# A change to a kernel

A Trainium2 kernel in raw Bass. Each change is traced through the code before it is run; then its result is given, and at the end why.

## The inputs

From the reference program:

~~~python
kernel_name = 'mk_seq_postln_d2_jaxref_r8_1966e7'
~~~

The reference program's inputs, by name, type and shape:

~~~text
L0_attn_x: float32 [16, 256, 128]
L0_attn_wq: float32 [128, 128]
L0_attn_wk: float32 [128, 128]
L0_attn_wv: float32 [128, 128]
L0_attn_wo: float32 [128, 128]
L0_ffn_Wfc_s: float32 [128, 512]
L0_ffn_bfc_s: float32 [512]
L0_ffn_Wproj_s: float32 [512, 128]
L0_ffn_bproj_s: float32 [128]
L0_ffn_Wr: float32 [128, 8]
L0_ffn_Wfc: float32 [8, 128, 512]
L0_ffn_bfc: float32 [8, 512]
L0_ffn_Wproj: float32 [8, 512, 128]
L0_ffn_bproj: float32 [8, 128]
L1_attn_Wq: float32 [128, 1024]
L1_attn_bq: float32 [1024]
L1_attn_Wk: float32 [128, 1024]
L1_attn_bk: float32 [1024]
L1_attn_Wv: float32 [128, 1024]
L1_attn_bv: float32 [1024]
L1_attn_Wo: float32 [1024, 128]
L1_attn_bo: float32 [128]
L1_ffn_ln_gamma: float32 [128]
L1_ffn_ln_beta: float32 [128]
L1_ffn_fc1_q: int32 [128, 512]
L1_ffn_fc1_scales: float32 [1, 512]
L1_ffn_fc1_bias: float32 [512]
L1_ffn_fc2_q: int32 [512, 128]
L1_ffn_fc2_scales: float32 [4, 128]
L1_ffn_fc2_bias: float32 [128]
~~~

## The kernel

This version passes the check below. Parts that the changes do not touch are left out, as marked.

~~~python
from contextlib import ExitStack
import numpy as np
import concourse.bass as bass
from concourse import mybir
F32 = mybir.dt.float32
BF16 = mybir.dt.bfloat16
F16 = mybir.dt.float16
U32 = mybir.dt.uint32
F32R = mybir.dt.float32r
I32 = mybir.dt.int32
ALU = mybir.AluOpType
ACT = mybir.ActivationFunctionType
# ... lines 13 to 15 left out
B, S = 16, 256
N = B * S
NT = N // P
TPB = S // P
# ... lines 20 to 25 left out
NE, HID = 8, 512
EXP = NE + 1
HC = HID // P
H1, DH1 = 16, 64
BLK = 512
# ... lines 31 to 34 left out
UNITS = 12
# ... lines 36 to 45 left out
FRONT = 6
# ... lines 47 to 50 left out
class Batch:
    def __init__(self, quad, rem, of=4, total=B):
        self.quad, self.rem, self.of, self.total = quad, rem, of, total
    def plus(self, k):
        r = self.rem + k
        return Batch(self.quad + r // self.of, r % self.of, self.of, self.total)
    def count(self, per, k=0):
        return self.quad * (self.of * per) + (self.rem * per + k)
    def fixed(self):
        return isinstance(self.quad, int)
    def index(self):
        return self.of * self.quad + self.rem if self.fixed() else None
    def valid(self):
        return not self.fixed() or 0 <= self.index() < self.total
# ... lines 65 to 75 left out
def over_sequences(eng, first, step, end=B + 1):
    for b in range(first, 2):
        step(Batch(b // 4, b % 4))
    loops = (B - 4) // 4
    with eng.Fori(0, loops) as i:
        for r in range(4):
            step(Batch(i, 2 + r).plus(0))
    for b in range(2 + 4 * loops, end):
        step(Batch(b // 4, b % 4))
AHEAD = 4
LATER = {0: 8, 10: 4, 11: 5, 12: 6, 13: 7}
def over_heads(eng, step):
    for b in range(-AHEAD, 2):
        step(Batch(b // 4, b % 4))
    loops = (B - AHEAD - 2) // 4
    with eng.Fori(0, loops) as i:
        for r in range(4):
            step(Batch(i, 2 + r).plus(0))
    for b in range(2 + 4 * loops, B):
        step(Batch(b // 4, b % 4))
# ... lines 96 to 102 left out
def over_pairs(eng, step):
# ... lines 104 to 106 left out
    with eng.Fori(0, loops) as i:
        for k in range(2, 4):
            step(Batch(i, 0, 2, NBLK).plus(k))
    for n in range(2 + 2 * loops, NBLK + 1):
        step(block4(n))
def block4(n):
    return Batch(n // 2, n % 2, 2, NBLK)
def expert(k):
    return (k + 1) % EXP
def build(nc, t):
    ctx = ExitStack()
    with ctx:
# ... lines 119 to 122 left out
        bank = [ctx.enter_context(nc.psum_tensor(f"bank{i}", [P, 512], F32)) for i in range(8)]
        X = sb("X", [P, NT, D])
# ... lines 125 to 224 left out
        beat = sb("beat", [P, UNITS + 1])
        xn = sb("xn", [P, TBK, D])
        with ExitStack() as stage1:
# ... lines 228 to 230 left out
            ET = sb1("ET", [P, UNITS, 512])
            w1 = sb1("w1", [P, EXP, HID])
        with ExitStack() as stage2:
# ... lines 234 to 244 left out
            spare = sb2("spare", [P, 8192 + UNITS * 512 - ARENA2 - 2 * BLK - EXP * HID - 4 * P - HID - ROUTED * TCOLS // 2])
# ... lines 246 to 249 left out
        ET3 = sb("ET3", [P, UNITS, 512])
# ... lines 251 to 257 left out
        probs, ge, wt, sel1, sel2, prb2 = (piece2(NT * NE).rearrange("p (n e) -> p n e", e=NE) for _ in range(6))
# ... lines 259 to 261 left out
        before = piece2(NE * (NT + 1)).rearrange("p (e n) -> p e n", e=NE)
# ... lines 263 to 273 left out
        hidS = pieceH(2 * HC * BLK).rearrange("p (r c t) -> p r c t", r=2, c=HC)
# ... lines 275 to 329 left out
        exp_done = sem("exp_done")
# ... lines 331 to 334 left out
        av_copied = sem("av_copied")
# ... lines 336 to 339 left out
        ln_step = sem("ln_step")
# ... lines 341 to 346 left out
        route_ready = sem("route_ready")
        gate_step = sem("gate_step")
        gate_exp = sem("gate_exp")
        sup_ready = sem("sup_ready")
        sgelu_done = sem("sgelu_done")
        sdown_ready = sem("sdown_ready")
        sacc_done = sem("sacc_done")
        chosen_ready = sem("chosen_ready")
        ranked = sem("ranked")
        slot_step = sem("slot_step")
        lanes_done = sem("lanes_done")
        ids_ready = sem("ids_ready")
        idx_ready = sem("idx_ready")
        tab_ready = sem("tab_ready")
        bias_in = sem("bias_in")
        bpart_step = sem("bpart_step")
        bscr_out = sem("bscr_out")
        brow_in = sem("brow_in")
        table_in = sem("table_in")
        shared_zeroed = sem("shared_zeroed")
        spread_in = sem("spread_in")
        t_xtr = sem("t_xtr")
        t_split = sem("t_split")
        t_up = sem("t_up")
        t_gelu = sem("t_gelu")
        t_tr = sem("t_tr")
        t_hT = sem("t_hT")
        t_down = sem("t_down")
        y_done = sem("y_done")
        c_idx = sem("c_idx")
        c_step = sem("c_step")
        c_rstd = sem("c_rstd")
        c_xn = sem("c_xn")
        c_kept = sem("c_kept")
        c_xT = sem("c_xT")
        c_copied = sem("c_copied")
        x1_out = [sem(f"x1_out{i}") for i in range(4)]
        xs_in = [sem(f"xs_in{i}") for i in range(4)]
        y_out = [sem(f"y_out{i}") for i in range(3)]
        yg_in = [sem(f"yg_in{i}") for i in range(2)]
        xt3_done = sem("xt3_done")
        w_coarse = sem("w_coarse")
        w1_split = sem("w1_split")
        w1_fined = sem("w1_fined")
        xp_done = sem("xp_done")
        w_fine = sem("w_fine")
        wv_fine = sem("wv_fine")
        ones_step = sem("ones_step")
        p3_ready = sem("p3_ready")
        relu_done = sem("relu_done")
        v3_done = sem("v3_done")
        s3_ready = sem("s3_ready")
        s3_taken = sem("s3_taken")
        num_ready = sem("num_ready")
        num_copied = sem("num_copied")
        att3_done = sem("att3_done")
        o3_ready = sem("o3_ready")
        ln3_step = sem("ln3_step")
        rstd3_step = sem("rstd3_step")
        xn3_done = sem("xn3_done")
        fq_in = sem("fq_in")
        deq_step = sem("deq_step")
        pre_step = sem("pre_step")
        prstd_step = sem("prstd_step")
        h_done = sem("h_done")
        bias_step = sem("bias_step")
        base_step = sem("base_step")
        hT_ready = sem("hT_ready")
        hT_copied = sem("hT_copied")
        hT_fine = sem("hT_fine")
        beta_step = sem("beta_step")
        up4_ready = sem("up4_ready")
        silu_done = sem("silu_done")
        down4_ready = sem("down4_ready")
# ... lines 421 to 426 stand in the diff
            def load_block(now):
                b = now.plus(AHEAD + 2)
                if now.fixed() and now.index() < 0:
                    wait(sp, vp_done, b.index() - 3)
                else:
                    sp.wait_ge(sc_ready, now.count(UNITS, UNITS))
                if not b.valid():
                    return
                at = b.count(S)
                src = t["xT"][:, at:at + S] if b.fixed() else t["xT"][:, bass.ds(at, S)]
                sp.dma_start(xb[:, b.rem, :], src).then_inc(xb_in[b.rem], 16)
            sp.dma_start(a0[:, :, :], t["a0"]).then_inc(a0_in, 16)
            load_block(Batch(-2, 2))
            sp.dma_start(rope[:, :, :], t["rope"]).then_inc(rope_in, 16)
            load_block(Batch(-2, 3))
            for dst, name in ((wr, "wr"), (rank, "rank")):
                sp.dma_start(dst[:, :], t[name]).then_inc(wr_in, 16)
            sp.dma_start(brem[:, 0, :], t["ball"]).then_inc(wr_in, 16)
            for dst, name in ((identb, "identb"), (maskb, "maskb"), (identf, "identf")):
                sp.dma_start(dst[:, :], t[name]).then_inc(w_in, 16)
            for lo in (0, 64):
                sp.dma_start(stack[lo + KST:lo + KST + NS, :, 1, :, :].rearrange("p r h t -> p r (h t)"),
                             t["ones"]).then_inc(w_in, 16)
            def step(b):
                nxt, n = b.plus(1), b.plus(AHEAD)
                if nxt.valid():
                    slot = nxt.rem % 2
                    sp.wait_ge(nmt_copied, nxt.count(1, 1))
                    sp.dma_start(maxscr[slot].rearrange("s h t -> (s h) t"),
                                 nmt[0:NS * H0, slot, :]).then_inc(max_out, 16)
                    sp.wait_ge(max_out, nxt.count(16, 16))
                    for q in range(2):
                        row = 64 * q + KST
                        sp.dma_start(stack[row:row + NS, nxt.rem, 0, :, :].rearrange("p (g h) t -> p g (h t)", g=2),
                                     maxscr[slot].rearrange("s (g q h) t -> q s g (h t)", g=2, q=2)[q]
                                     ).then_inc(max_in[nxt.rem], 16)
                if n.valid():
                    slot = n.rem % 2
                    sp.wait_ge(part_step, n.count(3, 3))
                    sp.dma_start(scr[slot].rearrange("i d h t -> (d h) i t"), parts[:, :, :]).then_inc(scr_out, 16)
                    load_block(b)
                    sp.wait_ge(scr_out, n.count(16, 16))
                    for q in range(2):
                        row = 64 * q
                        for m in (3, 2, 1):
                            src = bass.AP(scr.tensor, slot * 2 * NS * DK0 * ROW + q * ROW // 2,
                                          [[ROW, m * DK0], [(2 * NS - m) * DK0 * ROW, 2], [1, ROW // 2]])
                            sp.dma_start(stack[row:row + m * DK0, n.rem, :, :, :].rearrange("p k h t -> p k (h t)"),
                                         src).then_inc(stack_in[n.rem], 16)
                            row += m * DK0
            over_heads(sp, step)
            for dst, name in ((bq, "bq"), (bk, "bk"), (dtab, "dtab"), (fb1, "fb1"), (fs1, "fs1"), (gam, "gam"), (bet, "bet")):
                sp.dma_start(dst[:, :], t[name]).then_inc(w3_in, 16)
            sp.dma_start(wo[:, :, :], t["wo"].rearrange("(c p) n -> p c n", p=P)).then_inc(w3_in, 16)
            for dst, name in ((bv, "bv"), (bo, "bo"), (fb2, "fb2")):
                sp.dma_start(dst[:, :], t[name].partition_broadcast(P)).then_inc(w3_in, 16)
            sp.dma_start(sumb[:, :, :], t["sumb"]).then_inc(bias_in, 16)
            sp.dma_start(moec[:, :], t["moec"]).then_inc(bias_in, 16)
            sp.wait_ge(bpart_step, 5)
            sp.dma_start(bscr.rearrange("s (p n) -> p s n", p=P), bparts[:, :, :]).then_inc(bscr_out, 16)
            sp.wait_ge(bscr_out, 16)
            sp.dma_start(brow[0:NS, :], bscr).then_inc(brow_in, 16)
            sp.wait_ge(shared_zeroed, 1)
            sp.dma_start(shared_row[0:NS, :], bscr[:, NE * (HID + D):]).then_inc(brow_in, 16)
            sp.wait_ge(sc_ready, UNITS * B)
            sp.wait_ge(max_ready, UNITS * B)
            sp.wait_ge(av_ready, 4 * B)
            sp.dma_start(table, t["table"]).then_inc(table_in, 16)
            sp.dma_start(number, t["number"]).then_inc(table_in, 16)
# ... lines 496 to 528 left out
        def _(pe):
# ... lines 530 to 554 left out
            def max_pair(b, p):
                first = max_bank(b, p)
# ... lines 557 to 560 left out
                wait(pe, max_taken, b.count(UNITS, 2 * p - (2 if early(b) else 0)))
# ... lines 562 to 568 left out
                for n in range(len(heads)):
                    for side in range(2):
                        rows, hp = head_rows(pair[side][n], KST)
                        nc.tensor.matmul(bank[first + side][:, n * keys:(n + 1) * keys],
                                         stack[rows, b.rem, 0, hp, q0:q0 + P], stack[rows, b.rem, 1, hp, 0:keys],
                                         start=(n == 0), stop=False, skip_group_check=True)
                for side in range(2):
                    diag = bank[first + side][:, :].rearrange("p (h k) -> p h k", k=keys)[:, :, keys - P:keys]
                    nc.tensor.matmul(diag, identb[:, :], maskb[:, None, :].to_broadcast([P, len(heads), P]),
                                     start=False, stop=True, skip_group_check=True).then_inc(max_ready, 1)
            def score_pair(b, p):
                if p == 0:
                    pe.wait_ge(max_in[b.rem], (b.quad + 1) * 32)
                    if b.fixed() and b.index() == 0:
                        pe.wait_ge(max_taken, 2 * UNITS)
                wait(pe, exp_done, b.count(UNITS, 2 * p))
# ... lines 585 to 599 left out
            def weigh_values(b, g):
                pe.wait_ge(sel_done, b.count(UNITS, 6 * (g // 2) + 5 + g % 2))
                if g == 0:
                    pe.wait_ge(v_copied, b.count(1, 1))
                if g % 2 == 0:
                    wait(pe, av_copied, b.count(2, g // 2 - 1))
                out = bank[4 + g // 2][:, (g % 2) * S:(g % 2 + 1) * S]
                v = V0[:, b.rem]
                for r in range(HG):
                    h = HG * g + r
                    q = slice(VW * r, VW * (r + 1))
                    nc.tensor.matmul(out[q, :], v[:, 0, h, :], ET[:, 3 * g + r // 2, (r % 2) * S:(r % 2 + 1) * S],
                                     start=(g % 2 == 0), stop=False, skip_group_check=True)
                for r in range(HG):
                    h = HG * g + r
                    q = slice(VW * r, VW * (r + 1))
                    last = nc.tensor.matmul(out[q, P:S], v[:, 1, h, :], ET[:, 3 * g + 2, r * P:(r + 1) * P],
                                            start=False, stop=True, skip_group_check=True)
                last.then_inc(av_ready, 1)
            def transpose_values(b, a):
                pe.wait_ge(av_copied, b.count(2, a + 1))
                if a == 0:
                    pe.wait_ge(rope_read, b.plus(5).count(2, 2) if b.plus(5).valid() else 2 * B)
                else:
                    pe.wait_ge(v_copied, b.plus(4).count(1, 1) if b.plus(4).valid() else B)
                    if not b.plus(2).valid():
                        pe.wait_ge(ln_step, b.count(5, -4))
                for g in range(2):
                    for i in range(TPB):
                        at = (i * 2 + g) * P
                        last = nc.tensor.transpose(bank[7 - a][:, at:at + P],
                                                   av0[:, a, g * S + i * P:g * S + (i + 1) * P], identf[:, :])
                last.then_inc(avT_ready, 1)
            def transpose_max(b):
                pe.wait_ge(nm_step, b.count(4, 4))
                wait(pe, ln_step, b.count(5, -14))
# ... lines 636 to 642 left out
            def transpose_att(b):
                pe.wait_ge(att_done, b.count(2, 2))
                wait(pe, xT_copied, b.count(1, 0))
                for i in range(TPB):
                    last = nc.tensor.transpose(bank[7][:, i * P:(i + 1) * P], att0[:, i, :], identf[:, :])
                last.then_inc(attT_ready, 1)
            def out_project(b):
                pe.wait_ge(attT_copied, b.count(1, 1))
                for i in range(TPB):
                    last = nc.tensor.matmul(bank[6][:, i * D:(i + 1) * D], attT0[:, i * P:(i + 1) * P], a0[:, 5, :],
                                            start=True, stop=True)
                last.then_inc(wo_ready, 1)
            def transpose_norm(b):
                pe.wait_ge(xn_done, b.count(1, 1))
                if b.plus(1).valid():
                    pe.wait_ge(att_done, b.count(2, 3))
                else:
                    pe.wait_ge(attT_copied, B)
                for i in range(TPB):
                    last = nc.tensor.transpose(bank[7][:, i * P:(i + 1) * P], xn[:, i, :], identf[:, :])
                last.then_inc(xT_ready, 1)
            def route(first, end):
                if first == 0:
                    pe.wait_ge(wr_in, 48)
                    pe.wait_ge(max_taken, B * UNITS)
                pe.wait_ge(xT_copied, -(-end // TPB))
                for i in range(first, end):
                    last = nc.tensor.matmul(bank[2][:, i * NE:(i + 1) * NE], XT[:, i * P:(i + 1) * P], wr[:, :],
                                            start=True, stop=True)
                return last
            def keep_on(ps, count):
                unit = identb[:, None, :].to_broadcast([P, 4, P])
                for _ in range(count):
                    nc.tensor.matmul(ps[:, :].rearrange("p (r n) -> p r n", r=4), identb[:, :], unit, start=True, stop=True)
            def step(b):
                now, nxt, nxt2, prev, prev2 = b, b.plus(1), b.plus(2), b.plus(-1), b.plus(-2)
                values, n = b.plus(AHEAD - 1), b.plus(AHEAD)
                if b.fixed() and b.index() in (-2, -1):
                    pe.wait_ge(w_in, 80)
                    keep_on(bank[5], 36 if b.index() == -2 else 8)
                if b.fixed() and b.index() == B - 2:
                    pe.wait_ge(max_taken, B * UNITS)
                for p in range(UNITS // 2):
                    if b.fixed() and b.index() >= B - 2:
                        keep_on(bank[3], 2)
                    if now.valid():
                        score_pair(now, p)
                    if nxt2.valid():
                        max_pair(nxt2, p)
                    if p == 0:
                        if nxt.valid():
                            transpose_max(nxt)
                        if prev.valid():
                            weigh_values(prev, 2)
                            weigh_values(prev, 3)
                    if p == 1 and n.valid():
                        project(n)
                    if p == 2:
                        if values.valid():
                            project_values(values)
                        if prev.valid():
                            transpose_values(prev, 0)
                    if p == 3 and prev.valid():
                        transpose_values(prev, 1)
                    if p == 4:
                        if prev2.valid():
                            transpose_norm(prev2)
                        if now.valid():
                            weigh_values(now, 0)
                    if p == 5:
                        if prev.valid():
                            transpose_att(prev)
                        if now.valid():
                            weigh_values(now, 1)
                        if prev.valid():
                            out_project(prev)
                    if b.fixed() and b.index() == B - 1:
                        early = NT - 4 * TPB
# ... lines 721 to 741 stand in the diff
                pe.wait_ge(xp_done, 2 * n + 2)
                if n == 0:
                    pe.wait_ge(w1_fined, 1)
                if n == FRONT:
                    pe.wait_ge(t_gelu, TILES)
                    pe.wait_ge(t_hT, TILES)
                    pe.wait_ge(y_done, TILES)
# ... lines 749 to 761 stand in the diff
                if n == 0:
                    pe.wait_ge(brow_in, 32)
                for i in range(TBK):
                    out = shared_bank(n)[:, i * D:(i + 1) * D]
                    nc.tensor.matmul(out, ones_b[:, :], shared_row, start=True, stop=False,
                                     skip_group_check=True)
                    for c in range(HC):
                        last = nc.tensor.matmul(out, hidS[:, n % 2, c, i * P:(i + 1) * P], w2[:, NE, c, :],
                                                start=False, stop=(c == HC - 1), skip_group_check=True)
                last.then_inc(sdown_ready, 1)
            def rank_tokens():
                pe.wait_ge(bias_in, 32)
                pe.wait_ge(chosen_ready, 1)
                for k in range(2):
                    last = nc.tensor.matmul(bank[7][:, k * NT * NE:(k + 1) * NT * NE], sumb[:, k, :], chosen,
                                            start=True, stop=True)
                last.then_inc(ranked, 1)
            def list_tokens(q):
                pe.wait_ge(lanes_done, q + 1)
                for k in range(PER):
                    last = nc.tensor.matmul(bank[6][:, 0:TCOLS], at_lane[:, q, :, k], at_tile[:, q, :, k],
                                            start=(q + k == 0), stop=(q * PER + k == ROUTED - 1))
                last.then_inc(ids_ready, 1)
            def turn_rows(k):
                pe.wait_ge(xs_in[k % 4], 16 * (k // 4 + 1))
                wait(pe, t_split, 2 * (k - 1))
                nc.tensor.transpose(bank[4 + k % 2][:, 0:P], xs[:, k % 4, :], identf[:, :]).then_inc(t_xtr, 1)
            chosen_expert = {}
            def expert_up(k):
                chosen_expert[k] = e = pe.value_load(tab[0:1, k:k + 1], min_val=0, max_val=NE - 1)
                pe.wait_ge(t_split, 2 * k + 2)
                wait(pe, t_gelu, k - 1)
                out = bank[k % 2][:, :]
                nc.tensor.matmul(out, ones_b[:, :], brow[:, bass.ds(e * HID, HID)], start=True, stop=False)
                for n, (v, u) in enumerate(PRODUCTS):
                    last = nc.tensor.matmul(out, xsT[:, k % 2, u, :],
                                            w1p[v][:, bass.ds(e, 1), :].rearrange("p o n -> p (o n)"),
                                            start=False, stop=(n == 2))
                last.then_inc(t_up, 1)
            def turn_hidden(k):
                pe.wait_ge(t_gelu, k + 1)
                wait(pe, t_hT, k - 1)
                for c in range(HC):
                    last = nc.tensor.transpose(bank[2 + k % 2][:, c * P:(c + 1) * P],
                                               hidt[:, k % 2, c * P:(c + 1) * P], identf[:, :])
                last.then_inc(t_tr, 1)
            def expert_down(k):
                e = chosen_expert.pop(k)
                pe.wait_ge(t_hT, k + 1)
                wait(pe, y_done, k - 1)
                out = bank[6 + k % 2][:, 0:D]
                nc.tensor.matmul(out, ones_b[:, :], brow[:, bass.ds(e * D + NE * HID, D)], start=True, stop=False,
                                 skip_group_check=True)
                for c in range(HC):
                    last = nc.tensor.matmul(out, hidT[:, k % 2, c * P:(c + 1) * P],
                                            w2[:, bass.ds(e, 1), c, :].rearrange("p o d -> p (o d)"),
# ... lines 818 to 824 stand in the diff
                    shared_down(n)
                    if n == 0:
                        rank_tokens()
                    if n == LIST:
                        for q in range(CHUNKS):
                            list_tokens(q)
            shared(0, FRONT)
            pe.wait_ge(sacc_done, FRONT)
            pe.wait_ge(w1_fined, EXP)
            pe.wait_ge(tab_ready, 1)
            turn_rows(0)
            turn_rows(1)
            expert_up(0)
            for k in range(TILES):
                if k + 1 < TILES:
                    expert_up(k + 1)
                if k + 2 < TILES:
                    turn_rows(k + 2)
                turn_hidden(k)
                if k > 0:
                    expert_down(k - 1)
            expert_down(TILES - 1)
            shared(FRONT, NBLK)
            def transpose_sum(b):
                pe.wait_ge(c_xn, b.count(1, 1))
                if not b.fixed() or b.index() >= 2:
                    pe.wait_ge(num_copied, b.count(HG, -2 * HG + 2))
                for i in range(TPB):
                    last = nc.tensor.transpose(bank[4][:, i * P:(i + 1) * P], xn[:, i, :], identf[:, :])
                last.then_inc(c_xT, 1)
            def turn_beta():
                pe.wait_ge(sacc_done, NBLK)
                pe.wait_ge(w3_in, 14 * 16)
                pe.wait_ge(deq_step, 4)
                for c in range(HC):
                    last = nc.tensor.matmul(bank[7][:, c:c + 1], f1[:, c * P:(c + 1) * P].bitcast(F32), bet[:, :],
                                            start=True, stop=True)
                last.then_inc(beta_step, 1)
            pe.wait_ge(y_done, TILES)
            def project3(b, j):
                if j == 0:
                    pe.wait_ge(xt3_done, b.count(2, 2))
                if j < 10:
                    wait(pe, relu_done, b.count(16, 2 * (j - 1)) if j >= 2 else 0)
                if j < 2:
                    wait(pe, v3_done, b.count(4, -1 + j))
                if j >= 10:
                    pe.wait_ge(v3_done, b.count(4, j - 9))
                ps = bank[j % 2]
                x = xt3[:, b.rem % 2]
                if j < 8:
                    for k in range(2):
                        for n, (v, u) in enumerate(PRODUCTS):
                            last = nc.tensor.matmul(ps[:, k * S:(k + 1) * S], wqkv[v][:, k, j * P:(j + 1) * P],
                                                    x[:, u, :], start=(n == 0), stop=(n == 2))
                else:
                    if b.fixed() and b.index() == 0 and j == 8:
                        pe.wait_ge(wv_fine, 1)
                    i, half = divmod(j - 8, 2)
                    for n, (v, u) in enumerate(PRODUCTS):
                        last = nc.tensor.matmul(ps[:, :], x[:, u, i * P:(i + 1) * P],
                                                wqkv[v][:, 2, half * 512:(half + 1) * 512], start=(n == 0), stop=(n == 2))
                last.then_inc(p3_ready, 1)
            def scores3(b, i):
                half, _, u, pairs = unit3(2 * i)
                pe.wait_ge(relu_done, b.count(16, 2 * pairs[-1] + 2))
                wait(pe, s3_taken, b.count(UNITS, 2 * i))
                k0 = P if u == 2 else 0
                n_q = S - k0
# ... lines 894 to 900 left out
            def weigh3(b, g):
                pe.wait_ge(s3_taken, b.count(UNITS, 6 * (g // 2) + 6))
# ... lines 903 to 941 left out
            def cosformer(b, beside={}):
                nxt, prev = b.plus(1), b.plus(-1)
                for i in range(UNITS // 2):
# ... lines 945 to 965 left out
            cosformer(Batch(-1, 2))
# ... lines 967 to 969 left out
            cosformer(Batch(-1, 3))
# ... lines 971 to 1001 left out
            last_b = Batch(0, B - 1).plus(0)
# ... lines 1003 to 1027 left out
        def _(dve):
# ... lines 1029 to 1039 left out
            def pass_on():
                nc.vector.tensor_copy(beat[:, UNITS:UNITS + 1], mhalf[:, 0:1])
# ... lines 1042 to 1047 left out
            def take_max(b, i):
                g, u = paired(i)
                dve.wait_ge(max_ready, b.count(UNITS, i + 1))
# ... lines 1051 to 1058 left out
            def split_max(b):
                dve.wait_ge(max_taken, b.count(UNITS, UNITS))
# ... lines 1061 to 1079 left out
            def residual(b):
# ... lines 1081 to 1084 left out
                nc.vector.tensor_tensor(yres[:, 0:TPB, :], bank[6][:, 0:TPB * D].rearrange("p (t d) -> p t d", d=D),
                                        x, op=ALU.add).then_inc(ln_step, 1)
            def statistics(b):
                dve.wait_ge(ln_step, b.count(5, 1))
                for i in range(TPB):
                    nc.vector.bn_stats(bst[:, i, :], yres[:, i, :]).then_inc(ln_step, 1)
            def aggregate(b):
                dve.wait_ge(ln_step, b.count(5, 3))
                pass_on()
                for i in range(TPB):
                    nc.vector.bn_aggr(mv[:, i, :], bst[:, i, :]).then_inc(ln_step, 1)
# ... lines 1096 to 1103 left out
            def step(b):
                nxt2, prev, prev2, n = b.plus(2), b.plus(-1), b.plus(-2), b.plus(AHEAD)
                for p in range(UNITS // 2):
# ... lines 1107 to 1124 left out
            def gated(ins):
                steps[0] += 1
                ins.then_inc(gate_step, 1)
                dve.wait_ge(gate_step, steps[0])
# ... lines 1129 to 1132 left out
            dve.wait_ge(sc_ready, UNITS * B)
            dve.wait_ge(max_ready, UNITS * B)
            last_b = Batch(0, B - 1).plus(0)
            apply_norm(Batch(0, B - 2).plus(0))
# ... lines 1137 to 1142 left out
            dve.wait_ge(route_ready, 1)
            gated(nc.vector.tensor_reduce(gmax, logits, axis=AX.X, op=ALU.max))
            gated(nc.vector.tensor_tensor(probs, logits, every(gmax), op=ALU.subtract))
            dve.wait_ge(gate_exp, 1)
            gated(nc.vector.tensor_reduce(gsum, prb2, axis=AX.X, op=ALU.add))
            gated(nc.vector.reciprocal(grec, gsum))
            gated(nc.vector.tensor_tensor(probs, prb2, every(grec), op=ALU.mult))
            for p, top, wm, sel in ((probs, top1, wmax, sel1), (prb2, top2, wmax2, sel2)):
# ... lines 1151 to 1155 left out
                if sel is sel1:
                    gated(nc.vector.scalar_tensor_tensor(prb2, sel1, -4.0, probs, op0=ALU.mult, op1=ALU.add))
# ... lines 1158 to 1163 left out
            def shared_sum(n):
# ... lines 1165 to 1168 left out
                nc.vector.tensor_tensor(x, bank[(4 if n < FRONT else 6) + n % 2][:, :]
# ... lines 1170 to 1229 left out
            for n in range(LIST + 1, FRONT):
# ... lines 1231 to 1291 left out
            def add_bias3(b, u):
                dve.wait_ge(p3_ready, b.count(UNITS, u + 9))
# ... lines 1294 to 1299 left out
            def weight3(b, j):
                dve.wait_ge(s3_ready, b.count(UNITS, j + 1))
# ... lines 1302 to 1377 left out
            def cosformer(b):
                nxt, prev, prev2 = b.plus(1), b.plus(-1), b.plus(-2)
                for j in range(UNITS):
# ... lines 1381 to 1405 left out
            cosformer(Batch(-1, 2))
            for n in range(FRONT, NBLK):
# ... lines 1408 to 1435 left out
            last_b = Batch(0, B - 1).plus(0)
# ... lines 1437 to 1483 left out
        def _(act):
# ... lines 1485 to 1491 left out
            def load_expert(e):
                if isinstance(e, int):
                    n = expert(e) - 1
                    first, second = (t["w1s"], t["w2s"]) if n < 0 else (t["w1"][n], t["w2"][n])
                    act.dma_start(w1[:, e, :], first).then_inc(w1_in, 16)
# ... lines 1497 to 1513 left out
            def exponentials(b, i):
                g, u = paired(i)
                act.wait_ge(sc_ready, b.count(UNITS, i + 1))
                if u == 0:
                    wait(act, av_ready, b.count(4, g - 3))
                nc.scalar.activation(ET[:, 3 * g + u, :], bank[i % 2][:, :], ACT.Exp, scale=DK0 ** -0.5).then_inc(exp_done, 1)
            def copy_values(b):
                act.wait_ge(vp_done, b.count(1, 1))
                wait(act, av_ready, b.count(4, -12))
                nc.scalar.activation(V0[:, b.rem, :, :, 0:DK0],
                                     bank[6][:, 0:TPB * D].rearrange("p (t h d) -> p t h d", t=TPB, d=DK0),
                                     ACT.Copy).then_inc(v_copied, 1)
            def first_part(b):
                act.wait_ge(rope_step, b.count(1, 1))
                wait(act, scr_out, b.count(16, 0))
                nc.scalar.activation(part(0), qk[:, :, :], ACT.Copy).then_inc(part1, 1)
            def copy_av(b, a):
                act.wait_ge(av_ready, b.count(4, 2 * a + 2))
                wait(act, avT_ready, b.count(2, a - 1))
                nc.scalar.activation(av0[:, a], bank[4 + a][:, :], ACT.Copy).then_inc(av_copied, 1)
            def second_part(b):
                act.wait_ge(part_step, b.count(3, 1))
                nc.scalar.activation(part(1), rem1[:, :, :], ACT.Copy).then_inc(part_step, 1)
            def copy_att(b):
                act.wait_ge(attT_ready, b.count(1, 1))
                wait(act, wo_ready, b.count(1, 0))
                nc.scalar.activation(attT0[:, :], bank[7][:, 0:S], ACT.Copy).then_inc(attT_copied, 1)
            def copy_tokens(b):
                act.wait_ge(xT_ready, b.count(1, 1))
                at = b.count(S)
                x = XT[:, at:at + S] if b.fixed() else XT[:, bass.ds(at, S)]
                nc.scalar.activation(x, bank[7][:, 0:S], ACT.Copy).then_inc(xT_copied, 1)
            def copy_max(b):
                act.wait_ge(nmt_ready, b.count(1, 1))
                wait(act, max_out, b.count(16, -16))
                nc.scalar.activation(nmt[:, b.rem % 2, :], bank[6][:, 0:S // 2].bitcast(BF16), ACT.Copy).then_inc(nmt_copied, 1)
            def step(b):
                nxt, prev, prev2 = b.plus(1), b.plus(-1), b.plus(-2)
                values, n = b.plus(AHEAD - 1), b.plus(AHEAD)
                for i in range(UNITS):
                    if b.valid():
                        exponentials(b, i)
                    if i == 1 and nxt.valid():
                        copy_max(nxt)
                    if i == 2 and prev.valid():
                        copy_av(prev, 1)
                    if i == 5 and values.valid():
                        copy_values(values)
                    if i == 6 and n.valid():
                        first_part(n)
                    if i == 8 and n.valid():
                        second_part(n)
                    if i == 9 and prev2.valid():
                        copy_tokens(prev2)
                if prev.valid():
                    copy_att(prev)
                if b.valid():
                    copy_av(b, 0)
                load_later(b)
            act.wait_ge(consts, 1)
            over_heads(act, step)
            def coarse(experts):
                for k in experts:
                    nc.scalar.activation(w1_coarse[:, k, :], w1[:, k, :], ACT.Copy).then_inc(w1_split, 1)
            last_b = Batch(0, B - 1).plus(0)
            copy_av(last_b, 1)
            copy_tokens(Batch(0, B - 2).plus(0))
            act.wait_ge(max_ready, UNITS * B)
            act.wait_ge(w1_in, (1 + 2 * EXP) * 16)
# ... lines 1583 to 1599 stand in the diff
                wait(act, y_out[k % 3], 16 * (k // 3))
                nc.scalar.activation(ys[:, k % 3, :], bank[6 + k % 2][:, 0:D], ACT.Copy).then_inc(y_done, 1)
            for k in range(TILES):
                act.wait_ge(t_up, k + 1)
                wait(act, t_tr, k - 1)
                nc.scalar.activation(hidt[:, k % 2, :], bank[k % 2][:, :], ACT.Gelu_apprx_tanh).then_inc(t_gelu, 1)
                if k > 0:
                    copy_result(k - 1)
            copy_result(TILES - 1)
            for n in range(FRONT, NBLK):
                shared_gelu(n)
            act.wait_ge(w3_in, 14 * 16)
            for k, w in enumerate((wq, wk, wv)):
                nc.scalar.activation(wqkv[0][:, k, :], w[:, :], ACT.Copy).then_inc(w_coarse, 1)
            def copy_sum(b):
                act.wait_ge(c_xT, b.count(1, 1))
                at = b.count(S)
                x = XT[:, at:at + S] if b.fixed() else XT[:, bass.ds(at, S)]
                nc.scalar.activation(x, bank[4][:, 0:S], ACT.Copy).then_inc(c_copied, 1)
            def cosformer(b, beside={}):
                nxt, prev = b.plus(1), b.plus(-1)
                def copy_num(b, g):
                    act.wait_ge(num_ready, b.count(8, 2 * g + 2))
                    wait(act, att3_done, b.count(HG, g - 3))
                    nc.scalar.activation(num[:, 2 * g:2 * g + 2, :].rearrange("p c t -> p (c t)"), bank[4][:, :], ACT.Copy).then_inc(num_copied, 1)
                for j in range(UNITS):
                    if j in beside:
                        beside[j]()
                    if j < 8 and nxt.valid():
                        act.wait_ge(p3_ready, nxt.count(UNITS, j + 1))
                        if j == 0:
                            wait(act, s3_ready, nxt.count(UNITS, -UNITS))
                        for k, bias in enumerate((bq, bk)):
                            nc.scalar.activation(QK[:, nxt.rem % 2, k, j, :], bank[j % 2][:, k * S:(k + 1) * S],
                                                 ACT.Relu, bias=bias[:, j:j + 1]).then_inc(relu_done, 1)
                    if j in (0, 2) and prev.valid():
                        copy_num(prev, 2 + j // 2)
                    if j in (7, 9) and b.valid():
                        copy_num(b, (j - 7) // 2)
                if b.plus(2).valid():
                    copy_sum(b.plus(2))
            cosformer(Batch(-1, 2))
            cosformer(Batch(-1, 3))
            act.wait_ge(spread_in, 16)
            nc.scalar.activation(spread_r[:, :, :], spread, ACT.Copy).then_inc(w_coarse, 1)
            over_sequences(act, 0, cosformer, end=B)
            def activations(n):
                for c in range(HC):
                    act.wait_ge(up4_ready, n * HC + c + 1)
                    if c == 0:
                        wait(act, down4_ready, n - 1)
                    nc.scalar.activation(yT[:, n % 2, c, :], bank[c][:, :], ACT.Silu,
                                         bias=beta1[:, 1, c:c + 1], scale=fs1[:, c:c + 1]).then_inc(silu_done, 1)
            def copy_tokens4(n):
                act.wait_ge(hT_ready, n + 1)
                wait(act, up4_ready, n * HC - HC)
                nc.scalar.activation(hT[0][:, n % 2, :], bank[7][:, :], ACT.Identity,
                                     bias=none[:, :], scale=gam[:, :]).then_inc(hT_copied, 1)
            def apply_last(n):
                act.wait_ge(rstd4_step, 4 * n + 4)
                act.wait_ge(hT_ready, n + 1)
                for i in range(TBK):
                    last = nc.scalar.activation(normed[:, n * TBK + i, :], yo[:, n % 2, i, :], ACT.Identity,
                                                bias=offsetz[:, i:i + 1], scale=rstdz[:, i:i + 1])
                last.then_inc(xo_done, 1)
            def apply_half(n, half):
                act.wait_ge(rstd4_step, 4 * n + 4 * half + 4)
                act.wait_ge(hT_ready, n + 1)
                for i in (2 * half, 2 * half + 1):
# ... lines 1669 to 1676 left out
            last_b = Batch(0, B - 1).plus(0)
# ... lines 1678 to 1680 left out
            act.wait_ge(s3_ready, UNITS * B)
# ... lines 1682 to 1696 left out
        def _(pool):
# ... lines 1698 to 1707 left out
            def select(b, i):
                g, u = paired(i)
                pool.wait_ge(exp_done, b.count(UNITS, i + 1))
# ... lines 1711 to 1716 left out
            def deviation(b):
                pool.wait_ge(ln_step, b.count(5, 5))
# ... lines 1719 to 1736 left out
            def step(b):
# ... lines 1738 to 1740 left out
                for i in range(UNITS):
# ... lines 1742 to 1756 left out
            for at in range(-AHEAD, B):
                step(Batch(at // 4, at % 4))
            def split_block(n):
                halves = xp_tail if n == FRONT + 1 else xp
                wait(pool, sup_ready, min(n, FRONT) * HC)
                x = XT[:, n * BLK:(n + 1) * BLK]
                nc.gpsimd.tensor_copy(halves[:, 0, :], x).then_inc(xp_done, 1)
                pool.wait_ge(xp_done, 2 * n + 1)
                nc.gpsimd.tensor_tensor(halves[:, 1, :], x, halves[:, 0, :].bitcast(F32), op=ALU.subtract).then_inc(xp_done, 1)
# ... lines 1766 to 1771 left out
            deviation(Batch(0, B - 2).plus(0))
            keep(Batch(0, B - 2).plus(0))
            pool.wait_ge(sc_ready, UNITS * B)
            pool.wait_ge(max_ready, UNITS * B)
# ... lines 1776 to 1780 left out
            last_b = Batch(0, B - 1).plus(0)
# ... lines 1782 to 1787 left out
            for n in range(3, FRONT):
# ... lines 1789 to 1802 left out
            for k in range(TILES):
# ... lines 1804 to 1807 left out
                if k in (20, 30):
                    split_block(FRONT + (k == 30))
# ... lines 1810 to 1843 left out
            def cosformer(b):
# ... lines 1845 to 1849 left out
                if nxt2.valid():
                    finish_sum(nxt2)
                    wait(pool, p3_ready, nxt2.count(UNITS, -UNITS))
# ... lines 1853 to 1864 left out
            cosformer(Batch(-1, 2))
            cosformer(Batch(-1, 3))
# ... lines 1867 to 1894 left out
            last_b = Batch(0, B - 1).plus(0)
# ... lines 1896 to 1977 left out
~~~

## The check

Each version is built for the chip and then run in the instruction-level simulator with its race detector on. The run must end, and the outputs must be finite and agree with the reference within bounds. A version can fail by a data race, a semaphore race, a deadlock, NaN or inf, wrong values, a read of memory that it has not written, or a refusal by the build. The simulator fills memory that was never written with NaN and refuses most reads of bytes that still belong to an earlier tile.

## Change 1, to the kernel above

~~~diff
--- before.py
+++ after.py
@@ -421,6 +421,8 @@
         z_step = sem("z_step")
         rstd4_step = sem("rstd4_step")
         xo_done = sem("xo_done")
+        def shared_chunk(n, c):
+            return bank[4] if (n, c) == (0, 2) else bank[c]
         block = ctx.enter_context(nc.Block())
         @block.sync
         def _(sp):
@@ -721,21 +723,6 @@
                         route(early * p // 6, early * (p + 1) // 6)
             pe.wait_ge(a0_in, 16)
             over_heads(pe, step)
-            last_b = Batch(0, B - 1).plus(0)
-            weigh_values(last_b, 2)
-            weigh_values(last_b, 3)
-            transpose_values(last_b, 0)
-            transpose_norm(Batch(0, B - 2).plus(0))
-            transpose_values(last_b, 1)
-            route(NT - 4 * TPB, NT - 2 * TPB)
-            transpose_att(last_b)
-            out_project(last_b)
-            route(NT - 2 * TPB, NT - TPB)
-            transpose_norm(last_b)
-            route(NT - TPB, NT).then_inc(route_ready, 1)
-            pe.wait_ge(exp_done, B * UNITS)
-            pe.wait_ge(av_copied, 2 * B)
-            pe.wait_ge(ln_step, 5 * B)
             def shared_bank(n):
                 return bank[(4 if n < FRONT else 6) + n % 2]
             def shared_up(n):
@@ -749,13 +736,31 @@
                 halves = xp_tail if n == FRONT + 1 else xp
                 for c in range(HC):
                     wait(pe, sgelu_done, n * HC + c - 3)
-                    if (n, c) == (0, 2):
+                    if (n, c) == (1, 2):
                         pe.wait_ge(gate_step, 2)
                     for k, (v, u) in enumerate(PRODUCTS):
                         w = ws_fine[:, c * P:(c + 1) * P] if v else w1_coarse[:, NE, c * P:(c + 1) * P]
-                        last = nc.tensor.matmul(bank[c][:, :], w, halves[:, u, :],
+                        last = nc.tensor.matmul(shared_chunk(n, c)[:, :], w, halves[:, u, :],
                                                 start=(k == 0), stop=(k == 2))
                     last.then_inc(sup_ready, 1)
+            last_b = Batch(0, B - 1).plus(0)
+            weigh_values(last_b, 2)
+            weigh_values(last_b, 3)
+            transpose_values(last_b, 0)
+            transpose_norm(Batch(0, B - 2).plus(0))
+            transpose_values(last_b, 1)
+            route(NT - 4 * TPB, NT - 2 * TPB)
+            transpose_att(last_b)
+            out_project(last_b)
+            route(NT - 2 * TPB, NT - TPB)
+            pe.wait_ge(exp_done, B * UNITS)
+            pe.wait_ge(av_copied, 2 * B)
+            shared_up(0)
+            transpose_norm(last_b)
+            route(NT - TPB, NT).then_inc(route_ready, 1)
+            pe.wait_ge(exp_done, B * UNITS)
+            pe.wait_ge(av_copied, 2 * B)
+            pe.wait_ge(ln_step, 5 * B)
             def shared_down(n):
                 pe.wait_ge(sgelu_done, n * HC + HC)
                 wait(pe, sacc_done, n - 1)
@@ -818,7 +823,8 @@
                                             start=False, stop=(c == HC - 1), skip_group_check=True)
                 last.then_inc(t_down, 1)
             def shared(first, end):
-                shared_up(first)
+                if first > 0:
+                    shared_up(first)
                 for n in range(first, end):
                     if n + 1 < end:
                         shared_up(n + 1)
@@ -1583,17 +1589,18 @@
             coarse([NE, 0, 1])
             copy_att(last_b)
             coarse(range(2, NE))
-            copy_tokens(last_b)
-            act.wait_ge(gate_step, 2)
-            nc.scalar.activation(prb2, probs, ACT.Exp).then_inc(gate_exp, 1)
             def shared_gelu(n):
                 for c in range(HC):
                     act.wait_ge(sup_ready, n * HC + c + 1)
                     if c == 0:
                         wait(act, sdown_ready, n - 1)
-                    nc.scalar.activation(hidS[:, n % 2, c, :], bank[c][:, :], ACT.Gelu_apprx_tanh,
+                    nc.scalar.activation(hidS[:, n % 2, c, :], shared_chunk(n, c)[:, :], ACT.Gelu_apprx_tanh,
                                          bias=b1[:, 0, c:c + 1]).then_inc(sgelu_done, 1)
-            for n in range(FRONT):
+            shared_gelu(0)
+            copy_tokens(last_b)
+            act.wait_ge(gate_step, 2)
+            nc.scalar.activation(prb2, probs, ACT.Exp).then_inc(gate_exp, 1)
+            for n in range(1, FRONT):
                 shared_gelu(n)
             def copy_result(k):
                 act.wait_ge(t_down, k + 1)
~~~

### Trace

1. The diff, hunk by hunk.
- Hunk 1 adds `shared_chunk(n, c)`: bank 4 for (0, 2), else `bank[c]`.
- Hunk 2 removes the tail of the tensor queue before `shared_bank`, including its waits on `exp_done`, `av_copied` and `ln_step`.
- Hunk 3 moves the `gate_step` wait from (0, 2) to (1, 2), writes through `shared_chunk`, and restores the tail with two waits and `shared_up(0)` before `transpose_norm(last_b)`. The three old waits still follow `route(...).then_inc(route_ready, 1)`.
- Hunk 4 makes `shared(0, FRONT)` skip `shared_up(0)`.
- Hunk 5 moves `shared_gelu(0)` on ScalarE before `copy_tokens(last_b)`, reads through `shared_chunk`, and starts the loop at 1.

2. Call counts. `shared_up` runs for n=0 in the tail. `shared(0, 6)` then calls `shared_up(1)` to `shared_up(5)`, and `shared(6, 8)` calls `shared_up(6)` and `shared_up(7)`. That is 8 blocks of 4 increments, so `sup_ready` still ends at 32. `shared_gelu` runs 0, then 1 to 5, then 6 and 7, so `sgelu_done` also reaches 32. Both sides name one bank for each (n, c).

3. Does the early `shared_up(0)` overwrite live logits? `route` puts them in bank 2, columns up to 32*8 = 256. A start matmul there would clear bits and overwrite columns. Block 0 writes banks 0, 1, 4 and 3, so bank 2 is untouched. The last two logit tiles (30 and 31) land later, with `start=True, stop=True` each. No accumulation remains open across them, so this closes.

4. Are banks 0, 1 and 3 free? ScalarE reads banks 0 and 1 in `exponentials`, and the added `pe.wait_ge(exp_done, B * UNITS)` covers all 192 reads. Bank 3 held maxima and `keep_on` output. At b = B-2 the tensor queue waited for `max_taken >= B * UNITS`, and nobody reads the `keep_on` writes.

5. Is bank 4 free? `weigh_values(b, 0)` and `(b, 1)` fill bank 4, and `copy_av` reads it. The added `pe.wait_ge(av_copied, 2 * B)` gives 32, which needs both copies of sequence 15. ScalarE issues `copy_av(last_b, 1)` long before `shared_gelu(0)`, and it depends on `av_ready` from `weigh_values(last_b, 3)`, earlier on the tensor queue. There is no cycle. The tail transposes use banks 7 and 6, not 4.

6. Bank 4 is also `shared_bank(0)`. Could `shared_down(0)` overwrite chunk (0, 2) before the gelu reads it? It first waits for `sgelu_done >= 0 * HC + HC = 4`, the fourth gelu, and chunk 2 is the third. `shared_up(1)` does not touch bank 4. Closed by that wait.

7. Block 1 by hand: the waits are `sgelu_done` 1, 2, 3 and 4 for c = 0 to 3. Chunk 0 reuses bank 0 after gelu (0, 0). Chunk 1 reuses bank 1 after gelu (0, 1). Chunk 3 reuses bank 3 after gelu (0, 3). Chunk 2 enters bank 2, whose readers are `tensor_reduce(gmax, logits)` and the subtraction. These are gated increments 1 and 2, and `pe.wait_ge(gate_step, 2)` is now at (1, 2). For block 2, c = 2 waits for 7, gelu (1, 2). The later blocks keep the original mapping.

8. Does a PSUM collision arise in the overlap? The Trainium skill's PSUM page says engines on one bank and quadrant at once collide, whatever the address. While VectorE reads bank 6 in `residual(last_b)`, TensorE writes 0, 1, 4 and 3. While ScalarE reads 0, 1, 4 and 3 in the gelu, TensorE writes bank 7 for `transpose_norm(last_b)` and bank 2 for `route`. All these are disjoint. The `transpose_norm` write to bank 7 keeps its wait on `attT_copied >= B`.

9. Deadlock check between TensorE and ScalarE. ScalarE order is `coarse([NE, 0, 1])`, `copy_att(last_b)`, `coarse(range(2, NE))`, gelu 0, `copy_tokens(last_b)`. TensorE order is `transpose_att`, `out_project`, `route` to tile 30, block 0, `transpose_norm(last_b)`, `route`. `route` to tile 30 needs `xT_copied >= 15`, and ScalarE has already issued `copy_tokens` for sequence 14. Gelu 0 needs only `sup_ready` 1 to 4, and its `sdown_ready` bound is -1. Nothing in block 0 waits for gelu: its bounds are -3, -2, -1 and 0. This pair makes progress.

10. Block 0 also needs `xp_done >= 2` and `w1_fined >= 1`. `split_block(0)` has a zero `sup_ready` bound and reads XT columns 0 to 511, from sequences 0 and 1. If it stands behind `deviation(last_b)`, that waits for `ln_step` 80, fed by VectorE after `out_project`, which precedes block 0. `split_block(1)` needs `sup_ready` 4. In the passing code that could come only after the last normalisation, so it cannot stand before `deviation(last_b)`.

11. The producer of `w1_fined` is in lines left out. Its first increment would close a new cycle, one the passing code did not have, only if queued behind `route_ready` or something fed by `transpose_norm(last_b)`. The printed lines show no such edge. The coarse copy of NE is already issued before gelu 0 on ScalarE.

12. Operands of the early gelu: `b1` must be loaded. The printed ScalarE wait `w1_in >= (1 + 2 * EXP) * 16` precedes it, but the loads behind the extra 16 are left out. The move does not pass any printed wait except `xT_ready` and `gate_step`, neither a load. The w1 coarse operand is ordered through whatever fines it.

13. `hidS` is carved by `pieceH`, whose base is left out. Its first write no longer follows `gate_step >= 2`. It still follows `sup_ready`, hence all exponentials, all `av_copied`, `weigh_values`, `transpose_att` and `out_project` on TensorE. Only the last sequence's residual, statistics and normalisation could still be running. Their printed `xn` is a separate tensor. An overlay on the others is not shown.

14. The second `exp_done` and `av_copied` waits are already met and harmless. `ln_step >= 5 * B` still precedes `shared_down`, `rank_tokens` in bank 7 and `list_tokens` in bank 6.

15. The riskiest new access is chunk (0, 2) in bank 4: `av_copied >= 2 * B` closes it in front and `sgelu_done >= 4` behind. The residual risk is in the unprinted `w1_fined` producer and `hidS` base. A pass is expected.

Verdict before the run: it passes the check (chance of passing: 80 in 100).

### Result

The version passed the check. It also gave the right result on a Trainium2 chip.

## Why change 1 passed

A near version failed with a data race:

~~~text
PsumBankConflict: PSUM bank conflict (core 0): PE WRITE(bank2) and the earlier DVE READ(bank2) both use PSUM bank 2, partitions 0-31, and nothing orders them: the earlier instruction is DVE instruction #496 and engine PE is only synchronized with DVE instructions through #495.
Prior Instruction I-11725 : DVE TensorReduce wait:S[route_ready]>=1 out=[dt.float32@arena2_set+1536:[[4224, 128], [1, 32]]] in=[dt.float32@bank2_set:[[512, 128], [8, 32], [1, 8]]] op=AluOpType.max axis=AxisListType.X  update:S[gate_step]++1
[cut]
~~~

From that version to this one:

~~~diff
--- before.py
+++ after.py
@@ -737,4 +737,6 @@
                 for c in range(HC):
                     wait(pe, sgelu_done, n * HC + c - 3)
+                    if (n, c) == (1, 2):
+                        pe.wait_ge(gate_step, 2)
                     for k, (v, u) in enumerate(PRODUCTS):
                         w = ws_fine[:, c * P:(c + 1) * P] if v else w1_coarse[:, NE, c * P:(c + 1) * P]
@@ -764,5 +766,4 @@
                 wait(pe, sacc_done, n - 1)
                 if n == 0:
-                    pe.wait_ge(gate_step, 2)
                     pe.wait_ge(brow_in, 32)
                 for i in range(TBK):
~~~

The easiest place to break is bank 2. `route` leaves the logits there, and VectorE reads them twice: `tensor_reduce(gmax, logits)` and the subtraction into `probs`. These are the first two `gate_step` increments. Block 0 can now run before the last route because `shared_chunk` sends chunk (0, 2) to bank 4. The first shared write into bank 2 is therefore chunk (1, 2), where `pe.wait_ge(gate_step, 2)` stands.

The near version had that wait in `shared_down` under `n == 0`. `shared(0, FRONT)` calls `shared_up(1)` before `shared_down(0)`, so TensorE wrote bank 2 before reaching it. The message names that pair: PE WRITE(bank2) against DVE instruction #496, the TensorReduce that updates `gate_step`, with PE synchronized only through #495. The earlier `ln_step` wait does not cover that reduce. The rule comes from the message, and the Trainium skill's PSUM page agrees: two engines in one bank and quadrant must be kept apart.

Bank 4 is protected in front by the added `pe.wait_ge(av_copied, 2 * B)`, 32 copies. Behind, `shared_down(0)` waits for `sgelu_done` 4, while the gelu of chunk 2 is the third. Banks 0 and 1 are freed by `exp_done` at 192. The order across engines also holds: gelu 0 precedes `copy_tokens(last_b)` on ScalarE, and block 0 needs no gelu.

The trace in hindsight. Step 7 decided it: the waits for block 1 recount as 1, 2, 3, 4, and `gate_step` 2 guards chunk (1, 2). Steps 5 and 6 close bank 4.

Step 13 is false in "Only the last sequence's residual, statistics and normalisation could still be running". The sync queue's `bscr`, `brow` and `shared_row` transfers may also be in flight, since TensorE waits for `brow_in` only in `shared_down`; `split_block(1)` may overlap once `sup_ready` is 4.

Steps 10, 11, 12 and 13 rested on left-out lines: the place of `split_block(0)`, the `w1_fined` producer, the load of `b1` and the base of `pieceH`. The simulator pass shows no deadlock or detected race from them there; the chip's right result is a separate run.

To carry over. When a block of matmuls is hoisted ahead of the last reads of a PSUM bank, find the first remaining write to that bank in issue order, counting blocks issued ahead. Check that the wait on the bank's readers stands before that write and not merely in a later stage of the same block number.
